# A change to a kernel

A Trainium2 kernel in Tile for eight cores. Each change is traced through the code before it is run; then its result is given, and at the end why.

## The inputs

From the reference program:

~~~python
kernel_name = 'mk_audio_tower_d1_tok_aud1d512_r4_1fe26c'
~~~

The reference program's inputs, by name, type and shape, before any split over the cores:

~~~text
x: bfloat16 [64, 5000]
L0_tok_weight: bfloat16 [16, 5000, 128]
L0_tok_bias: bfloat16 [16, 128]
L0_tok_mask: bfloat16 [5000, 128]
L0_attn_gamma: bfloat16 [128]
L0_attn_w_qkv: bfloat16 [128, 1536]
L0_attn_b_qkv: bfloat16 [1536]
L0_attn_w_a: bfloat16 [128, 512]
L0_attn_b_a: bfloat16 [512]
L0_attn_w_out: bfloat16 [512, 128]
L0_attn_b_out: bfloat16 [128]
L0_ffn_Ws: bfloat16 [128, 8]
L0_ffn_bs: bfloat16 [8]
L0_ffn_W1: bfloat16 [8, 128, 512]
L0_ffn_b1: bfloat16 [8, 512]
L0_ffn_W2: bfloat16 [8, 512, 128]
L0_ffn_b2: bfloat16 [8, 128]
~~~

## The kernel

This version passes the check below.

~~~python
import concourse.bass as bass
import concourse.tile as tile
from concourse import mybir
from concourse.masks import make_identity
BF = mybir.dt.bfloat16
F32 = mybir.dt.float32
U32 = mybir.dt.uint32
ALU = mybir.AluOpType
ACTF = mybir.ActivationFunctionType
PSUM = bass.MemoryType.PSUM
NOSYNC = mybir.DependencyClass.NoSync
ALL = [list(range(8))]
G8 = ("core_a", "core_b", "hbm")
CH = 5
NQ = 125
QA = 112
E = 16
B = 64
T = 128
GROUPS = (2, 2, 3, 3, 2, 1, 1, 1, 1)
BANKS = ((0, 8), (8, 14), (14, 16))
def input_shard_spec():
    return {
        "x": (None, G8),
        "L0_tok_weight": (None, G8, None),
        "L0_tok_mask": (G8, None),
    }
def after(tc, dma, inst, why, cls=mybir.DependencyClass.Sync):
    tc.add_manual_dep(dma.ins, inst.ins.name,
                      mybir.DependencyInfo(cls, mybir.DependencyReason.DATA), reason=why)
def kernel(tc, ins, outs):
    nc = tc.nc
    x, W, mask = ins["x"], ins["L0_tok_weight"], ins["L0_tok_mask"]
    out = outs[0]
    W1, W2 = ins["L0_ffn_W1"], ins["L0_ffn_W2"]
    flat = "p a b -> p (a b)"
    with tc.sbuf_pool(name="sb", bufs=1) as sb, tc.tile_pool(name="ps", bufs=1, space=PSUM) as ps:
        wz = sb.tile([128, 512], BF, name="wz")
        nc.vector.memset(wz[:], 0.0)
        nwarm = [0]
        def keep_warm(n, tag):
            if n:
                nwarm[0] += 1
                wp = ps.tile([128, 512], F32, name=f"wp{nwarm[0]}", tag=tag)
                for _ in range(n):
                    nc.tensor.matmul(wp[:], wz[:, :128], wz[:], start=True, stop=True)
        with tc.manual_schedule(engines={mybir.EngineType.PE, mybir.EngineType.DVE, mybir.EngineType.Activation, mybir.EngineType.SP}):
            wv = W[:, :, :].rearrange("e (q c) p -> q e (c p)", c=CH)
            mview = mask[:, :].rearrange("(q c) p -> q (c p)", c=CH)
            wt = sb.tile([128, E, CH * 128], BF, name="wt")
            mk = sb.tile([128, CH * 128], BF, name="mk")
            xs = sb.tile([B, NQ * CH], BF, name="xs")
            nc.scalar.dma_start(out=xs[:], in_=x[:, :])
            nc.sync.dma_start(out=mk[:QA], in_=mview[:QA])
            nc.scalar.dma_start(out=mk[QA:NQ], in_=mview[QA:])
            nc.sync.dma_start(out=wt[:QA, 0:2], in_=wv[:QA, 0:2])
            nc.scalar.dma_start(out=wt[QA:NQ, 0:4], in_=wv[QA:, 0:4])
            nc.sync.dma_start(out=wt[:QA, 2:4], in_=wv[:QA, 2:4])
            nc.scalar.dma_start(out=wt[QA:NQ, 4:], in_=wv[QA:, 4:])
            nc.scalar.preload_act_table_set("natural_log_exp_and_others")
            e0 = 0
            for n in GROUPS:
                if e0 >= 4:
                    nc.sync.dma_start(out=wt[:QA, e0:e0 + n], in_=wv[:QA, e0:e0 + n])
                e0 += n
            wa = sb.tile([128, 512], BF, name="wa")
            nc.sync.dma_start(out=wa[:], in_=ins["L0_attn_w_a"][:, :])
            wqkv = sb.tile([128, 1536], BF, name="wqkv")
            nc.sync.dma_start(out=wqkv[:], in_=ins["L0_attn_w_qkv"][:, :])
            ident = sb.tile([128, 128], BF, name="ident")
            make_identity(nc, ident[:])
            ones = sb.tile([1, 128], BF, name="ones")
            nc.vector.memset(ones[:], 1.0)
            sel = sb.tile([E, 8, E], BF, name="sel")
            nc.gpsimd.tensor_copy(out=sel[:], in_=ident[:E, :E].unsqueeze(1).to_broadcast([E, 8, E]))
            cen = sb.tile([128, 128], BF, name="cen")
            cen_i = nc.gpsimd.tensor_scalar(out=cen[:], in0=ident[:], scalar1=-1.0 / 128.0, scalar2=None, op0=ALU.add)
            tb = sb.tile([E, 128], BF, name="tb")
            after(tc, nc.gpsimd.dma_start(out=tb[:], in_=ins["L0_tok_bias"][:, :]), cen_i, 'issue order', NOSYNC)
            rows = sb.tile([1, 1536 + 512 + 128 + 8 + 128], BF, name="rows")
            off = {}
            o = 0
            for nm, n in (("L0_attn_b_qkv", 1536), ("L0_attn_b_a", 512), ("L0_attn_b_out", 128),
                          ("L0_ffn_bs", 8), ("L0_attn_gamma", 128)):
                after(tc, nc.gpsimd.dma_start(out=rows[:, o:o + n], in_=ins[nm][:].unsqueeze(0)), cen_i, 'issue order', NOSYNC)
                off[nm] = o
                o += n
            def row(nm, a, n):
                return rows[:, off[nm] + a:off[nm] + a + n]
            wsr = sb.tile([128, 8], BF, name="wsr")
            after(tc, nc.gpsimd.dma_start(out=wsr[:], in_=ins["L0_ffn_Ws"][:, :]), cen_i, 'issue order', NOSYNC)
            b1 = sb.tile([8, 512], BF, name="b1")
            after(tc, nc.gpsimd.dma_start(out=b1[:], in_=ins["L0_ffn_b1"][:, :]), cen_i, 'issue order', NOSYNC)
            b2 = sb.tile([8, 128], BF, name="b2")
            after(tc, nc.gpsimd.dma_start(out=b2[:], in_=ins["L0_ffn_b2"][:, :]), cen_i, 'issue order', NOSYNC)
            avg = sb.tile([128, 128], BF, name="avg")
            nc.vector.memset(avg[:], 1.0 / 128.0)
            tiny = sb.tile([128, 1], F32, name="tiny")
            nc.vector.memset(tiny[:], 1e-36)
            epsb = sb.tile([128, 1], F32, name="epsb")
            nc.vector.memset(epsb[:], 1e-5)
            tri = sb.tile([128, 8, 16], BF, name="tri")
            nc.vector.memset(tri[:], 1.0)
            nc.gpsimd.affine_select(out=tri[:], in_=tri[:], compare_op=ALU.is_ge, fill=0.0, base=0,
                                    pattern=[[16, 8], [1, 16]], channel_multiplier=-1)
            nc.gpsimd.affine_select(out=tri[:], in_=tri[:], compare_op=ALU.is_ge, fill=0.0, base=0,
                                    pattern=[[-16, 8], [0, 16]], channel_multiplier=1)
            cm = sb.tile([128, 64], BF, name="cm")
            trif = tri[:].rearrange(flat)
            for g in range(2):
                nc.gpsimd.tensor_copy(out=cm[g * 64:(g + 1) * 64], in_=trif[g * 64:(g + 1) * 64, g * 64:(g + 1) * 64])
            io8 = sb.tile([128, 8], F32, name="io8")
            nc.gpsimd.iota(io8[:], pattern=[[1, 8]], base=0, channel_multiplier=0,
                           allow_small_or_imprecise_dtypes=True)
            onesq = sb.tile([128, 128], BF, name="onesq")
            nc.vector.memset(onesq[:], 1.0)
            pk = sb.tile([8, 2], F32, name="pk")
            nc.gpsimd.tensor_tensor(out=pk[:], in0=ident[:8, 0:2], in1=ident[:8, 2:4], op=ALU.add)
            nc.gpsimd.tensor_tensor(out=pk[:], in0=pk[:], in1=ident[:8, 4:6], op=ALU.add)
            nc.gpsimd.tensor_tensor(out=pk[:], in0=pk[:], in1=ident[:8, 6:8], op=ALU.add)
            dia = sb.tile([128, 8, 128], BF, name="dia")
            for e in range(8):
                nc.scalar.activation(out=dia[:, e], in_=ident[:], func=ACTF.Copy, scale=float(e + 1), bias=-1.0)
            keep_warm(5, "b7")
            xtp = ps.tile([128, CH, B], BF, name="xtp", tag="b0")
            xv = xs[:].rearrange("b (q c) -> b c q", c=CH)
            for c in range(CH):
                nc.tensor.transpose(xtp[:NQ, c], xv[:, c], ident[:B, :B])
            xt = sb.tile([128, CH, B], BF, name="xt")
            nc.vector.tensor_copy(out=xt[:NQ], in_=xtp[:NQ])
            keep_warm(5, "b7")
            hp = [ps.tile([128, b - a, B], F32, name=f"hp{i}", tag=t)
                  for i, ((a, b), t) in enumerate(zip(BANKS, ("b1", "b2", "b3")))]
            mine = sb.tile([128, B, E], BF, name="mine")
            recv = sb.tile([128, 8 * T], BF, name="recv")
            e0 = 0
            bk = 0
            for gi, n in enumerate(GROUPS):
                wm = sb.tile([128, n, CH * 128], BF, name=f"wm{gi}")
                nc.vector.tensor_tensor(out=wm[:NQ], in0=wt[:NQ, e0:e0 + n],
                                        in1=mk[:NQ].unsqueeze(1).to_broadcast([NQ, n, CH * 128]), op=ALU.mult)
                for k in range(n):
                    e = e0 + k
                    a, b = BANKS[bk]
                    for c in range(CH):
                        nc.tensor.matmul(hp[bk][:, e - a], wm[:NQ, k, c * 128:(c + 1) * 128], xt[:NQ, c],
                                         start=(e == a and c == 0), stop=(e == b - 1 and c == CH - 1),
                                         skip_group_check=True)
                    if e == b - 1:
                        dst = mine[:, :, a:b].rearrange("p b e -> p e b")
                        if bk < 2:
                            nc.scalar.copy(out=dst, in_=hp[bk][:])
                        else:
                            nc.vector.tensor_copy(out=dst, in_=hp[bk][:])
                        bk += 1
                e0 += n
                keep_warm((1, 2, 2, 1, 0, 0, 0, 0, 0)[gi], "b7")
            with tc.collective(replica_groups=ALL, shared_outs=[recv[:]], sems=1) as cc:
                (rs,) = cc.sems
                inc = cc.remote_dma_broadcast_einops(recv[:], mine[:].rearrange("p b e -> p (b e)"), remote_sem=rs,
                                                     rearrange="R p (S t) -> S p (R t)")
                cc.wait_inc(rs, inc, acquire=[recv[:]])
            bt = sb.tile([128, 128], BF, name="bt")
            btp = ps.tile([128, 128], F32, name="btp", tag="b5")
            nc.tensor.matmul(btp[:], tb[:], sel[:].rearrange("k a b -> k (a b)"), start=True, stop=True)
            nc.scalar.copy(out=bt[:], in_=btp[:])
            gp = ps.tile([128, 17], F32, name="gp", tag="b0")
            nc.tensor.matmul(gp[:, 0:1], row("L0_attn_gamma", 0, 128), ones[:, :1], start=True, stop=False,
                             skip_group_check=True)
            nc.tensor.matmul(gp[:, 1:9], ones[:], row("L0_ffn_bs", 0, 8), start=False, stop=False, skip_group_check=True)
            nc.tensor.matmul(gp[:, 9:17], cen[:], wsr[:], start=False, stop=True, skip_group_check=True)
            gps = sb.tile([128, 17], F32, name="gps")
            nc.scalar.copy(out=gps[:], in_=gp[:, 0:17])
            gam = gps[:, 0:1]
            bsb = gps[:, 1:9]
            wsc = gps[:, 9:17]
            qp = ps.tile([128, 4, 128], F32, name="qp", tag="b3")
            kp = ps.tile([128, 4, 128], F32, name="kp", tag="b4")
            vp = ps.tile([128, 512], F32, name="vp", tag="b6")
            az = ps.tile([128, 512], F32, name="az", tag="b1")
            nc.tensor.matmul(vp[:], ones[:], row("L0_attn_b_qkv", 1024, 512), start=True, stop=False)
            for c in range(4):
                nc.tensor.matmul(kp[:, c], row("L0_attn_b_qkv", 512 + c * 128, 128), ones[:], start=(c == 0), stop=False,
                                 skip_group_check=True)
            nc.tensor.matmul(az[:], ones[:], row("L0_attn_b_a", 0, 512), start=True, stop=False)
            for c in range(4):
                nc.tensor.matmul(qp[:, c], row("L0_attn_b_qkv", c * 128, 128), ones[:], start=(c == 0), stop=False,
                                 skip_group_check=True)
            keep_warm(3, "b7")
            blocks = [bt[:]] + [recv[:, r * T:(r + 1) * T] for r in range(8)]
            hc = ps.tile([128, 128], F32, name="hc", tag="b5")
            for i, blk in enumerate(blocks):
                red = nc.tensor.matmul(hc[:], cen[:], blk, start=(i == 0), stop=(i == 8))
            sq = sb.tile([128, 128], BF, name="sq")
            nc.scalar.activation(out=sq[:], in_=hc[:], func=ACTF.Square)
            gh = sb.tile([128, 128], F32, name="gh")
            nc.vector.tensor_scalar(out=gh[:], in0=hc[:], scalar1=gam, scalar2=None, op0=ALU.mult)
            keep_warm(1, "b7")
            var = ps.tile([128, 128], F32, name="var", tag="b0")
            nc.tensor.matmul(var[:], avg[:], sq[:], start=True, stop=True)
            lv = sb.tile([128, 128], F32, name="lv")
            nc.scalar.activation(out=lv[:], in_=var[:], func=ACTF.Ln, bias=tiny[:])
            sbc = sb.tile([128, 128], F32, name="sbc")
            nc.scalar.activation(out=sbc[:], in_=lv[:], func=ACTF.Exp, scale=-0.5)
            xT = sb.tile([128, 128], BF, name="xT")
            nc.vector.scalar_tensor_tensor(out=xT[:], in0=sbc[:], scalar=(1e-5 * 1e-24 / 128.0) ** -0.5, in1=gh[:],
                                           op0=ALU.min, op1=ALU.mult)
            keep_warm(3, "b7")
            wo = sb.tile([128, 4, 128], BF, name="wo")
            after(tc, nc.sync.dma_start(out=wo[:], in_=ins["L0_attn_w_out"][:, :].rearrange("(c p) d -> p c d", p=128)),
                  red, "behind the exchange")
            w1 = sb.tile([128, 8, 512], BF, name="w1")
            w2 = sb.tile([128, 8, 4, 128], BF, name="w2")
            w1v = W1[:, :, :].rearrange("e d f -> d e f")
            w2v = W2[:, :, :].rearrange("e (p c) d -> p e c d", c=4)
            for i in range(2):
                after(tc, nc.sync.dma_start(out=w1[:, i * 4:(i + 1) * 4], in_=w1v[:, i * 4:(i + 1) * 4]),
                      red, "behind the exchange")
            for i in range(2):
                after(tc, nc.sync.dma_start(out=w2[:, i * 4:(i + 1) * 4], in_=w2v[:, i * 4:(i + 1) * 4]),
                      red, "behind the exchange")
            nc.tensor.matmul(az[:], xT[:], wa[:], start=False, stop=True)
            for c in range(4):
                nc.tensor.matmul(kp[:, c], wqkv[:, 512 + c * 128:512 + (c + 1) * 128], xT[:], start=False, stop=(c == 3),
                                 skip_group_check=True)
            for c in range(4):
                nc.tensor.matmul(qp[:, c], wqkv[:, c * 128:(c + 1) * 128], xT[:], start=False, stop=(c == 3),
                                 skip_group_check=True)
            u = sb.tile([128, 512], BF, name="u")
            uc = sb.tile([128, 512], BF, name="uc")
            la = sb.tile([128, 512], BF, name="la")
            L = [ps.tile([128, 2, 128], F32, name=f"L{i}", tag=("b2", "b5")[i]) for i in range(2)]
            qb = sb.tile([128, 4, 128], BF, name="qb")
            ac = sb.tile([128, 4, 128], BF, name="ac")
            ai = sb.tile([128, 4, 128], F32, name="ai")
            qs = sb.tile([128, 4, 128], BF, name="qs")
            ks = sb.tile([128, 4, 128], BF, name="ks")
            vs = sb.tile([128, 512], BF, name="vs")
            for i in range(2):
                f = slice(i * 256, (i + 1) * 256)
                nc.scalar.activation(out=u[:, f], in_=az[:, f], func=ACTF.Exp, scale=-1.0)
                nc.vector.tensor_scalar(out=uc[:, f], in0=u[:, f], scalar1=1e10 - 1.0, scalar2=None, op0=ALU.min)
            for i in range(2):
                f = slice(i * 256, (i + 1) * 256)
                nc.scalar.activation(out=la[:, f], in_=uc[:, f], func=ACTF.Ln, bias=1.0)
                for c in (2 * i, 2 * i + 1):
                    nc.tensor.matmul(L[i][:, c % 2], la[:, c * 128:(c + 1) * 128], trif, start=(c % 2 == 0),
                                     stop=(c % 2 == 1), skip_group_check=True)
            nc.vector.tensor_scalar(out=qb[:], in0=qp[:], scalar1=0.125, scalar2=None, op0=ALU.mult)
            nc.tensor.matmul(vp[:], xT[:], wqkv[:, 1024:1536], start=False, stop=True)
            h = ps.tile([128, 128], F32, name="h", tag="b7")
            hT = ps.tile([128, 128], F32, name="hT", tag="b0")
            for i, blk in enumerate(blocks):
                nc.tensor.matmul(h[:], blk, ident[:], start=(i == 0), stop=False, skip_group_check=True)
                nc.tensor.matmul(hT[:], ident[:], blk, start=(i == 0), stop=False, skip_group_check=True)
            nc.tensor.matmul(h[:], ones[:], row("L0_attn_b_out", 0, 128), start=False, stop=False, skip_group_check=True)
            nc.tensor.matmul(hT[:], row("L0_attn_b_out", 0, 128), ones[:], start=False, stop=False, skip_group_check=True)
            for i in range(2):
                s = slice(2 * i, 2 * i + 2)
                nc.scalar.activation(out=ai[:, s], in_=L[i][:], func=ACTF.Exp)
                nc.vector.scalar_tensor_tensor(out=ks[:, s], in0=ai[:, s], scalar=1e8, in1=kp[:, s],
                                               op0=ALU.min, op1=ALU.mult)
                nc.scalar.activation(out=ac[:, s], in_=L[i][:], func=ACTF.Exp, scale=-1.0)
                nc.vector.tensor_tensor(out=qs[:, s], in0=qb[:, s], in1=ac[:, s], op=ALU.mult)
            nc.scalar.copy(out=vs[:], in_=vp[:])
            cmv = cm[:].unsqueeze(1).to_broadcast([128, 4, 64])
            at = []
            for par in range(2):
                s = ps.tile([128, 4, 64], F32, name=f"s{par}", tag=("b1", "b2")[par])
                lo = par * 64
                for c in range(4):
                    for g in range(2):
                        tk = slice(g * 64, (g + 1) * 64)
                        nc.tensor.matmul(s[tk, c], ks[lo:lo + 64, c, tk], qs[lo:lo + 64, c, tk], start=True, stop=True)
                a = sb.tile([128, 4, 64], BF, name=f"at{par}")
                nc.vector.tensor_tensor(out=a[:], in0=s[:], in1=cmv, op=ALU.mult)
                at.append(a)
            keep_warm(1, "b6")
            os_ = sb.tile([128, 4, 128], BF, name="os_")
            for g in range(2):
                tk = slice(g * 64, (g + 1) * 64)
                op_ = ps.tile([128, 4, 64], F32, name=f"op{g}", tag=f"b{3 + g}")
                for c in range(4):
                    for par in range(2):
                        hd = 2 * c + par
                        nc.tensor.matmul(op_[par * 64:(par + 1) * 64, c], vs[tk, hd * 64:(hd + 1) * 64], at[par][tk, c],
                                         start=True, stop=True)
                if g == 0:
                    nc.scalar.copy(out=os_[:, :, tk], in_=op_[:])
                else:
                    nc.vector.tensor_copy(out=os_[:, :, tk], in_=op_[:])
            keep_warm(1, "b6")
            for c in range(4):
                nc.tensor.matmul(h[:], os_[:, c], wo[:, c], start=False, stop=(c == 3), skip_group_check=True)
            for c in range(4):
                nc.tensor.matmul(hT[:], wo[:, c], os_[:, c], start=False, stop=(c == 3), skip_group_check=True)
            st2 = sb.tile([128, 6], F32, name="st2")
            mv2 = sb.tile([128, 2], F32, name="mv2")
            nc.vector.bn_stats(out=st2[:], in_=h[:])
            nc.vector.bn_aggr(out=mv2[:], in_=st2[:])
            ln2 = sb.tile([128, 1], F32, name="ln2")
            rs2 = sb.tile([128, 1], F32, name="rs2")
            hh = sb.tile([128, 128], F32, name="hh")
            nc.scalar.copy(out=hh[:], in_=hT[:])
            nc.scalar.activation(out=ln2[:], in_=mv2[:, 1:2], func=ACTF.Ln, bias=epsb[:])
            nc.scalar.activation(out=rs2[:], in_=ln2[:], func=ACTF.Exp, scale=-0.5)
            rl = ps.tile([128, 8], F32, name="rl", tag="b5")
            nc.tensor.matmul(rl[:], hh[:], wsc, start=True, stop=True)
            keep_warm(2, "b6")
            lgs = sb.tile([128, 8], F32, name="lgs")
            nc.vector.scalar_tensor_tensor(out=lgs[:], in0=rl[:], scalar=rs2[:], in1=bsb, op0=ALU.mult, op1=ALU.add)
            m8 = sb.tile([128, 8], F32, name="m8")
            nc.vector.max(out=m8[:], in_=lgs[:])
            i8 = sb.tile([128, 8], U32, name="i8")
            nc.vector.max_index(out=i8[:], in_max=m8[:], in_values=lgs[:])
            idf = sb.tile([128, 1], F32, name="idf")
            nc.vector.tensor_copy(out=idf[:], in_=i8[:, 0:1])
            nmr = sb.tile([128, 1], F32, name="nmr")
            nc.gpsimd.tensor_scalar(out=nmr[:], in0=mv2[:, 0:1], scalar1=rs2[:], scalar2=-1.0, op0=ALU.mult, op1=ALU.mult)
            x2 = sb.tile([128, 128], BF, name="x2")
            nc.scalar.activation(out=x2[:], in_=h[:], func=ACTF.Identity, scale=rs2[:], bias=nmr[:])
            nc.scalar.preload_act_table(ACTF.Gelu)
            keep_warm(4, "b6")
            D = sb.tile([128, 8, 128], BF, name="D")
            xm = sb.tile([128, 8, 128], BF, name="xm")
            xmps = []
            for i in range(4):
                ee = slice(i * 2, (i + 1) * 2)
                nc.vector.tensor_scalar(out=D[:, ee], in0=dia[:, ee], scalar1=idf[:], scalar2=None, op0=ALU.is_equal)
                xmp = ps.tile([128, 256], F32, name=f"xmp{i}", tag=f"b{1 + i}")
                nc.tensor.matmul(xmp[:], x2[:], D[:, ee].rearrange(flat), start=True, stop=True)
                xmps.append(xmp)
            ohb = sb.tile([128, 8], BF, name="ohb")
            nc.gpsimd.tensor_scalar(out=ohb[:], in0=io8[:], scalar1=idf[:], scalar2=None, op0=ALU.is_equal)
            ohp = ps.tile([8, 128], BF, name="ohp", tag="b0")
            ohT = sb.tile([8, 128], BF, name="ohT")
            ohk = sb.tile([8, 2, 128], BF, name="ohk")
            obp = ps.tile([128, 4, 128], F32, name="obp", tag="b5")
            Dp = D[:].rearrange("p (q k) t -> p k q t", k=2)
            for k in range(2):
                nc.tensor.matmul(obp[:], onesq[:], Dp[:, k], start=(k == 0), stop=(k == 1))
            for i in (0, 1, 3, 2):
                ee = slice(i * 2, (i + 1) * 2)
                if i % 2 == 0:
                    nc.vector.tensor_copy(out=xm[:, ee].rearrange(flat), in_=xmps[i][:])
                else:
                    nc.scalar.copy(out=xm[:, ee].rearrange(flat), in_=xmps[i][:])
            nc.tensor.transpose(ohp[:], ohb[:], ident[:])
            nc.vector.tensor_copy(out=ohT[:], in_=ohp[:])
            for k in range(2):
                nc.vector.tensor_scalar(out=ohk[:, k], in0=ohT[:], scalar1=pk[:, k:k + 1], scalar2=None, op0=ALU.mult)
            obc = sb.tile([128, 4, 128], BF, name="obc")
            nc.scalar.copy(out=obc[:], in_=obp[:])
            zs = [ps.tile([128, 128], F32, name=f"z{c}", tag=f"b{(6, 0, 1, 2)[c]}") for c in range(4)]
            gts = []
            def up(c, es):
                for e in es:
                    nc.tensor.matmul(zs[c][:], w1[:, e, bass.ds(c, 128, step=4)], xm[:, e], start=(e == 0), stop=(e == 7),
                                     skip_group_check=True)
            for i in range(2):
                for c in range(4):
                    up(c, (2 * i, 2 * i + 1))
            for c in range(4):
                nc.tensor.matmul(zs[c][:], b1[:, bass.ds(c, 128, step=4)], ohT[:], start=False, stop=False,
                                 skip_group_check=True)
            y = ps.tile([128, 256], F32, name="y", tag="b3")
            for k in range(2):
                nc.tensor.matmul(y[:, k * 128:(k + 1) * 128], ohk[:, k], b2[:], start=(k == 0), stop=False,
                                 skip_group_check=True)
            sh = sb.tile([128, 8], F32, name="sh")
            nc.vector.tensor_scalar(out=sh[:], in0=lgs[:], scalar1=m8[:, 0:1], scalar2=None, op0=ALU.subtract)
            th = sb.tile([128, 8], F32, name="th")
            nc.scalar.activation(out=th[:], in_=sh[:], func=ACTF.Tanh, scale=0.5)
            den = sb.tile([128, 8], F32, name="den")
            nc.vector.tensor_scalar(out=den[:], in0=th[:], scalar1=-1.0, scalar2=1.0, op0=ALU.mult, op1=ALU.add)
            rden = sb.tile([128, 8], F32, name="rden")
            nc.vector.reciprocal(out=rden[:], in_=den[:])
            ex = sb.tile([128, 8], F32, name="ex")
            nc.vector.scalar_tensor_tensor(out=ex[:], in0=th[:], scalar=1.0, in1=rden[:], op0=ALU.add, op1=ALU.mult)
            ssum = sb.tile([128, 1], F32, name="ssum")
            nc.vector.tensor_reduce(out=ssum[:], in_=ex[:], axis=mybir.AxisListType.X, op=ALU.add)
            pm = sb.tile([128, 1], F32, name="pm")
            nc.vector.reciprocal(out=pm[:], in_=ssum[:])
            h2s = sb.tile([128, 128], F32, name="h2s")
            nc.scalar.copy(out=h2s[:], in_=h[:])
            pp = sb.tile([128, 2], F32, name="pp")
            ohv = ohb[:].rearrange("p (q k) -> p k q", k=2)
            nc.vector.tensor_reduce(out=pp[:], in_=ohv, axis=mybir.AxisListType.X, op=ALU.add)
            nc.vector.tensor_scalar(out=pp[:], in0=pp[:], scalar1=pm[:], scalar2=None, op0=ALU.mult)
            for c in range(4):
                up(c, range(4, 8))
                gt_ = sb.tile([128, 128], BF, name=f"g{c}")
                nc.scalar.activation(out=gt_[:], in_=zs[c][:], func=ACTF.Gelu)
                gm = sb.tile([128, 4, 128], BF, name=f"gm{c}")
                nc.vector.tensor_tensor(out=gm[:], in0=obc[:], in1=gt_[:].unsqueeze(1).to_broadcast([128, 4, 128]),
                                        op=ALU.mult)
                gts.append(gm)
            for c in range(4):
                for q in range(4):
                    nc.tensor.matmul(y[:], gts[c][:, q], w2[:, 2 * q:2 * q + 2, c], start=False, stop=(c == 3 and q == 3),
                                     skip_group_check=True)
            ya = sb.tile([128, 128], F32, name="ya")
            nc.vector.scalar_tensor_tensor(out=ya[:], in0=y[:, 0:128], scalar=pp[:, 0:1], in1=h2s[:], op0=ALU.mult, op1=ALU.add)
            fin = sb.tile([128, 128], BF, name="fin")
            nc.vector.scalar_tensor_tensor(out=fin[:], in0=y[:, 128:256], scalar=pp[:, 1:2], in1=ya[:], op0=ALU.mult, op1=ALU.add)
            allr = sb.tile([128, 8 * 128], BF, name="allr")
            with tc.collective(replica_groups=ALL, shared_outs=[allr[:]], sems=1) as cc:
                (rs,) = cc.sems
                inc = cc.remote_dma_broadcast_einops(allr[:], fin[:], remote_sem=rs,
                                                     repeat="R (a b) p -> S (R a) (b p)", sizes={"b": 8})
                cc.wait_inc(rs, inc, acquire=[allr[:]])
            nc.sync.dma_start(out=out[:, :, :].rearrange("b e p -> (b e p)").rearrange("(q f) -> q f", q=128), in_=allr[:])
~~~

## The check

Each version is built for the chip and then run in the instruction-level simulator with its race detector on. The run must end, and the outputs must be finite and agree with the reference within bounds. A version can fail by a data race, a semaphore race, a deadlock, NaN or inf, wrong values, a read of memory that it has not written, or a refusal by the build. The simulator fills memory that was never written with NaN and refuses most reads of bytes that still belong to an earlier tile. Tile gives a tile its slot at its first write; tiles of one tag take their slots in the order in which the code first writes them, while other ready work may be reordered; a deadlock over slots is found when the kernel is built.

## Change 1, to the kernel above

~~~diff
--- before.py
+++ after.py
@@ -89,10 +89,12 @@
                 return rows[:, off[nm] + a:off[nm] + a + n]
             wsr = sb.tile([128, 8], BF, name="wsr")
             after(tc, nc.gpsimd.dma_start(out=wsr[:], in_=ins["L0_ffn_Ws"][:, :]), cen_i, 'issue order', NOSYNC)
-            b1 = sb.tile([8, 512], BF, name="b1")
-            after(tc, nc.gpsimd.dma_start(out=b1[:], in_=ins["L0_ffn_b1"][:, :]), cen_i, 'issue order', NOSYNC)
-            b2 = sb.tile([8, 128], BF, name="b2")
-            after(tc, nc.gpsimd.dma_start(out=b2[:], in_=ins["L0_ffn_b2"][:, :]), cen_i, 'issue order', NOSYNC)
+            b1 = sb.tile([128, 512], BF, name="b1")
+            nc.vector.memset(b1[:], 0.0)
+            after(tc, nc.gpsimd.dma_start(out=b1[:8], in_=ins["L0_ffn_b1"][:, :]), cen_i, 'issue order', NOSYNC)
+            b2 = sb.tile([128, 128], BF, name="b2")
+            nc.vector.memset(b2[:], 0.0)
+            after(tc, nc.gpsimd.dma_start(out=b2[:8], in_=ins["L0_ffn_b2"][:, :]), cen_i, 'issue order', NOSYNC)
             avg = sb.tile([128, 128], BF, name="avg")
             nc.vector.memset(avg[:], 1.0 / 128.0)
             tiny = sb.tile([128, 1], F32, name="tiny")
@@ -109,6 +111,10 @@
             trif = tri[:].rearrange(flat)
             for g in range(2):
                 nc.gpsimd.tensor_copy(out=cm[g * 64:(g + 1) * 64], in_=trif[g * 64:(g + 1) * 64, g * 64:(g + 1) * 64])
+            ohT = sb.tile([128, 128], BF, name="ohT")
+            nc.vector.memset(ohT[:], 0.0)
+            ohk = sb.tile([128, 2, 128], BF, name="ohk")
+            nc.vector.memset(ohk[:], 0.0)
             io8 = sb.tile([128, 8], F32, name="io8")
             nc.gpsimd.iota(io8[:], pattern=[[1, 8]], base=0, channel_multiplier=0,
                            allow_small_or_imprecise_dtypes=True)
@@ -182,30 +188,38 @@
             for c in range(4):
                 nc.tensor.matmul(kp[:, c], row("L0_attn_b_qkv", 512 + c * 128, 128), ones[:], start=(c == 0), stop=False,
                                  skip_group_check=True)
-            nc.tensor.matmul(az[:], ones[:], row("L0_attn_b_a", 0, 512), start=True, stop=False)
+            nc.tensor.matmul(az[:], ones[:], row("L0_attn_b_a", 0, 512), start=True, stop=False, skip_group_check=True)
             for c in range(4):
                 nc.tensor.matmul(qp[:, c], row("L0_attn_b_qkv", c * 128, 128), ones[:], start=(c == 0), stop=False,
                                  skip_group_check=True)
-            keep_warm(3, "b7")
+            h = ps.tile([128, 128], F32, name="h", tag="b7")
+            hT = ps.tile([128, 128], F32, name="hT", tag="b0")
+            nc.tensor.matmul(h[:], ones[:], row("L0_attn_b_out", 0, 128), start=True, stop=False, skip_group_check=True)
+            nc.tensor.matmul(hT[:], row("L0_attn_b_out", 0, 128), ones[:], start=True, stop=False, skip_group_check=True)
+            keep_warm(3, "b2")
             blocks = [bt[:]] + [recv[:, r * T:(r + 1) * T] for r in range(8)]
-            hc = ps.tile([128, 128], F32, name="hc", tag="b5")
+            hv = ps.tile([128, 2, 128], F32, name="hv", tag="b5")
+            hc, var = hv[:, 0], hv[:, 1]
+            def residual(bs):
+                for i in bs:
+                    nc.tensor.matmul(h[:], blocks[i], ident[:], start=False, stop=False, skip_group_check=True)
+                    nc.tensor.matmul(hT[:], ident[:], blocks[i], start=False, stop=False, skip_group_check=True)
             for i, blk in enumerate(blocks):
-                red = nc.tensor.matmul(hc[:], cen[:], blk, start=(i == 0), stop=(i == 8))
+                red = nc.tensor.matmul(hc, cen[:], blk, start=(i == 0), stop=(i == 8))
             sq = sb.tile([128, 128], BF, name="sq")
-            nc.scalar.activation(out=sq[:], in_=hc[:], func=ACTF.Square)
+            nc.scalar.activation(out=sq[:], in_=hc, func=ACTF.Square)
             gh = sb.tile([128, 128], F32, name="gh")
-            nc.vector.tensor_scalar(out=gh[:], in0=hc[:], scalar1=gam, scalar2=None, op0=ALU.mult)
-            keep_warm(1, "b7")
-            var = ps.tile([128, 128], F32, name="var", tag="b0")
-            nc.tensor.matmul(var[:], avg[:], sq[:], start=True, stop=True)
+            nc.vector.tensor_scalar(out=gh[:], in0=hc, scalar1=gam, scalar2=None, op0=ALU.mult)
+            residual(range(0, 2))
+            nc.tensor.matmul(var, avg[:], sq[:], start=True, stop=True)
             lv = sb.tile([128, 128], F32, name="lv")
-            nc.scalar.activation(out=lv[:], in_=var[:], func=ACTF.Ln, bias=tiny[:])
+            nc.scalar.activation(out=lv[:], in_=var, func=ACTF.Ln, bias=tiny[:])
             sbc = sb.tile([128, 128], F32, name="sbc")
             nc.scalar.activation(out=sbc[:], in_=lv[:], func=ACTF.Exp, scale=-0.5)
             xT = sb.tile([128, 128], BF, name="xT")
             nc.vector.scalar_tensor_tensor(out=xT[:], in0=sbc[:], scalar=(1e-5 * 1e-24 / 128.0) ** -0.5, in1=gh[:],
                                            op0=ALU.min, op1=ALU.mult)
-            keep_warm(3, "b7")
+            residual(range(2, 9))
             wo = sb.tile([128, 4, 128], BF, name="wo")
             after(tc, nc.sync.dma_start(out=wo[:], in_=ins["L0_attn_w_out"][:, :].rearrange("(c p) d -> p c d", p=128)),
                   red, "behind the exchange")
@@ -219,7 +233,9 @@
             for i in range(2):
                 after(tc, nc.sync.dma_start(out=w2[:, i * 4:(i + 1) * 4], in_=w2v[:, i * 4:(i + 1) * 4]),
                       red, "behind the exchange")
-            nc.tensor.matmul(az[:], xT[:], wa[:], start=False, stop=True)
+            for i in range(2):
+                f = slice(i * 256, (i + 1) * 256)
+                nc.tensor.matmul(az[:, f], xT[:], wa[:, f], start=False, stop=True, skip_group_check=True)
             for c in range(4):
                 nc.tensor.matmul(kp[:, c], wqkv[:, 512 + c * 128:512 + (c + 1) * 128], xT[:], start=False, stop=(c == 3),
                                  skip_group_check=True)
@@ -248,13 +264,6 @@
                                      stop=(c % 2 == 1), skip_group_check=True)
             nc.vector.tensor_scalar(out=qb[:], in0=qp[:], scalar1=0.125, scalar2=None, op0=ALU.mult)
             nc.tensor.matmul(vp[:], xT[:], wqkv[:, 1024:1536], start=False, stop=True)
-            h = ps.tile([128, 128], F32, name="h", tag="b7")
-            hT = ps.tile([128, 128], F32, name="hT", tag="b0")
-            for i, blk in enumerate(blocks):
-                nc.tensor.matmul(h[:], blk, ident[:], start=(i == 0), stop=False, skip_group_check=True)
-                nc.tensor.matmul(hT[:], ident[:], blk, start=(i == 0), stop=False, skip_group_check=True)
-            nc.tensor.matmul(h[:], ones[:], row("L0_attn_b_out", 0, 128), start=False, stop=False, skip_group_check=True)
-            nc.tensor.matmul(hT[:], row("L0_attn_b_out", 0, 128), ones[:], start=False, stop=False, skip_group_check=True)
             for i in range(2):
                 s = slice(2 * i, 2 * i + 2)
                 nc.scalar.activation(out=ai[:, s], in_=L[i][:], func=ACTF.Exp)
@@ -263,18 +272,21 @@
                 nc.scalar.activation(out=ac[:, s], in_=L[i][:], func=ACTF.Exp, scale=-1.0)
                 nc.vector.tensor_tensor(out=qs[:, s], in0=qb[:, s], in1=ac[:, s], op=ALU.mult)
             nc.scalar.copy(out=vs[:], in_=vp[:])
-            cmv = cm[:].unsqueeze(1).to_broadcast([128, 4, 64])
-            at = []
-            for par in range(2):
-                s = ps.tile([128, 4, 64], F32, name=f"s{par}", tag=("b1", "b2")[par])
-                lo = par * 64
-                for c in range(4):
-                    for g in range(2):
-                        tk = slice(g * 64, (g + 1) * 64)
-                        nc.tensor.matmul(s[tk, c], ks[lo:lo + 64, c, tk], qs[lo:lo + 64, c, tk], start=True, stop=True)
-                a = sb.tile([128, 4, 64], BF, name=f"at{par}")
-                nc.vector.tensor_tensor(out=a[:], in0=s[:], in1=cmv, op=ALU.mult)
-                at.append(a)
+            cmv = cm[:].unsqueeze(1).to_broadcast([128, 2, 64])
+            keep_warm(2, "b5")
+            sc_ = [ps.tile([128, 4, 64], F32, name=f"s{par}", tag=("b1", "b2")[par]) for par in range(2)]
+            at = [sb.tile([128, 4, 64], BF, name=f"at{par}") for par in range(2)]
+            for i in range(2):
+                cc_ = slice(2 * i, 2 * i + 2)
+                for c in (2 * i, 2 * i + 1):
+                    for par in range(2):
+                        lo = par * 64
+                        for g in range(2):
+                            tk = slice(g * 64, (g + 1) * 64)
+                            nc.tensor.matmul(sc_[par][tk, c], ks[lo:lo + 64, c, tk], qs[lo:lo + 64, c, tk],
+                                             start=True, stop=True)
+                for par in range(2):
+                    nc.vector.tensor_tensor(out=at[par][:, cc_], in0=sc_[par][:, cc_], in1=cmv, op=ALU.mult)
             keep_warm(1, "b6")
             os_ = sb.tile([128, 4, 128], BF, name="os_")
             for g in range(2):
@@ -306,7 +318,6 @@
             nc.scalar.activation(out=rs2[:], in_=ln2[:], func=ACTF.Exp, scale=-0.5)
             rl = ps.tile([128, 8], F32, name="rl", tag="b5")
             nc.tensor.matmul(rl[:], hh[:], wsc, start=True, stop=True)
-            keep_warm(2, "b6")
             lgs = sb.tile([128, 8], F32, name="lgs")
             nc.vector.scalar_tensor_tensor(out=lgs[:], in0=rl[:], scalar=rs2[:], in1=bsb, op0=ALU.mult, op1=ALU.add)
             m8 = sb.tile([128, 8], F32, name="m8")
@@ -333,33 +344,33 @@
             ohb = sb.tile([128, 8], BF, name="ohb")
             nc.gpsimd.tensor_scalar(out=ohb[:], in0=io8[:], scalar1=idf[:], scalar2=None, op0=ALU.is_equal)
             ohp = ps.tile([8, 128], BF, name="ohp", tag="b0")
-            ohT = sb.tile([8, 128], BF, name="ohT")
-            ohk = sb.tile([8, 2, 128], BF, name="ohk")
-            obp = ps.tile([128, 4, 128], F32, name="obp", tag="b5")
-            Dp = D[:].rearrange("p (q k) t -> p k q t", k=2)
-            for k in range(2):
-                nc.tensor.matmul(obp[:], onesq[:], Dp[:, k], start=(k == 0), stop=(k == 1))
             for i in (0, 1, 3, 2):
                 ee = slice(i * 2, (i + 1) * 2)
                 if i % 2 == 0:
                     nc.vector.tensor_copy(out=xm[:, ee].rearrange(flat), in_=xmps[i][:])
                 else:
                     nc.scalar.copy(out=xm[:, ee].rearrange(flat), in_=xmps[i][:])
-            nc.tensor.transpose(ohp[:], ohb[:], ident[:])
-            nc.vector.tensor_copy(out=ohT[:], in_=ohp[:])
-            for k in range(2):
-                nc.vector.tensor_scalar(out=ohk[:, k], in0=ohT[:], scalar1=pk[:, k:k + 1], scalar2=None, op0=ALU.mult)
-            obc = sb.tile([128, 4, 128], BF, name="obc")
-            nc.scalar.copy(out=obc[:], in_=obp[:])
             zs = [ps.tile([128, 128], F32, name=f"z{c}", tag=f"b{(6, 0, 1, 2)[c]}") for c in range(4)]
             gts = []
             def up(c, es):
                 for e in es:
                     nc.tensor.matmul(zs[c][:], w1[:, e, bass.ds(c, 128, step=4)], xm[:, e], start=(e == 0), stop=(e == 7),
                                      skip_group_check=True)
-            for i in range(2):
-                for c in range(4):
-                    up(c, (2 * i, 2 * i + 1))
+            for c in range(4):
+                up(c, (0, 1))
+            Dq = sb.tile([128, 4, 128], BF, name="Dq")
+            Dp = D[:].rearrange("p (q k) t -> p k q t", k=2)
+            nc.vector.tensor_tensor(out=Dq[:], in0=Dp[:, 0], in1=Dp[:, 1], op=ALU.add)
+            obp = ps.tile([128, 4, 128], F32, name="obp", tag="b5")
+            nc.tensor.transpose(ohp[:], ohb[:], ident[:])
+            nc.vector.tensor_copy(out=ohT[:8], in_=ohp[:])
+            for k in range(2):
+                nc.vector.tensor_scalar(out=ohk[:8, k], in0=ohT[:8], scalar1=pk[:, k:k + 1], scalar2=None, op0=ALU.mult)
+            for c in range(4):
+                up(c, (2, 3))
+            nc.tensor.matmul(obp[:], onesq[:], Dq[:].rearrange(flat), start=True, stop=True)
+            obc = sb.tile([128, 4, 128], BF, name="obc")
+            nc.scalar.copy(out=obc[:], in_=obp[:])
             for c in range(4):
                 nc.tensor.matmul(zs[c][:], b1[:, bass.ds(c, 128, step=4)], ohT[:], start=False, stop=False,
                                  skip_group_check=True)
~~~

### Trace

1. Hunks in order.
- `b1`, `b2` grow to 128 partitions: a memset by `nc.vector`, then a DMA into `[:8]`.
- `ohT`, `ohk` are allocated early with 128 partitions and zeroed.
- The `az` seed gains `skip_group_check`. `h` (b7) and `hT` (b0) are first written early, by the `L0_attn_b_out` seeds. `keep_warm(3)` moves to b2.
- `hc` and `var` become halves of `hv` (b5); `residual` adds blocks 0-1, then 2-8.
- The `az` product is split into two column halves, and the old `h`/`hT` block goes.
- `keep_warm(2, "b5")` is added; the scores `s0`, `s1` (b1, b2) are masked in halves, with `cmv` now [128, 2, 64].
- `keep_warm(2, "b6")` after `rl` is removed.
- In the expert part, `ohp` (b0) keeps its `tile()` line but its transpose moves below the first `up` calls; `Dq` is new; `obp` (b5) comes from one matmul; the writes go to `ohT[:8]` and `ohk[:8, k]`.

2. Wide biases. Are partitions 8-127 ever unwritten? `nc.vector.memset(b1[:], 0.0)` covers all 128 partitions and the DMA fills `b1[:8]`; the write-after-write dependency orders the two. `ohT` and `ohk` get the same memset and later `[:8]` writes. The contraction then has K = 128 with zeros in 120 rows on both sides, so the sums are unchanged. Both operands start at partition 0. Closed.

3. Early `h` and `hT`. b0 is written in the order `xtp`, `gp`, `hT`. `gp` is last read by `nc.scalar.copy(out=gps[:], ...)`, which needs only the three `gp` matmuls, so `hT`'s seed can start. b7 holds warm tiles with no reader, then `h`. Each seed has start=True and each bank holds that one group, so blocks 0-8 and later the four `wo` products add to it. The old code started with block 0 and added the bias last; the set of addends is the same. Is `keep_warm(3, "b2")` blocked? The previous b2 tile is `hp[1]`, read by a ScalarE copy into `mine` before the exchange; that is done without this instruction. The next b2 tile is `L[0]`. Closed.

4. `hv`. `hc` finishes at i = 8 and is read by Square and by `gh`. `var`'s start=True clears has_written over the bank, and the Trainium skill's PSUM page says that clears bits, not data; `hc` receives no further matmul, so nothing is lost. `gh` may still be reading `hc` when PE writes `var` in the same bank: they are the same tile, and the language serialises a same-bank pair of two engines within a tensor. `gh` depends on `hc` and `gam` only, so that wait ends. Closed.

5. `az` halves. Columns 0-255 and 256-511 each accumulate with start=False onto the seed, whose bits are set on all 512 columns. `u[:, f]` reads afterwards. Correct.

6. Attention. b5 order: `btp`, `hv`, `L1`, the warm tile, `rl`, `obp`. The warm tile waits for the `ac` activation at i = 1 that reads `L[1]`. That ScalarE queue position has before it only work on `L[0]`, `L[1]`, `az` and `vp`-independent lines, all fed by earlier PE instructions. The wait ends. Scores: i = 0 writes c = 0, 1 and masks `[:, 0:2]`; i = 1 writes c = 2, 3 and masks `[:, 2:4]`. Each matmul is start=True and single, so clearing bits harms no partial sum. `at[par]` is complete at all four c before the `op_` matmuls. `cmv` matches the [128, 2, 64] operand. Closed.

7. `Dq`. D columns viewed as (q k): Dq[:, q] = D[:, 2q] + D[:, 2q+1], both bf16, and the matmul with `onesq` gives what the two accumulated matmuls gave. `idf` matches at most one expert, so the entries stay `ident` values. The free size is 512, one bank. Closed.

8. Tag b0 in the expert part. The pool has bufs=1, so b0 is one slot. The tiles after `hT` are `ohp` and `z1`, since zs tags are `(6, 0, 1, 2)[c]`. Which is written first? In the passing code `nc.tensor.transpose(ohp[:], ohb[:], ident[:])` precedes every `up`, so b0 goes `hT`, `ohp`, `z1`, and `z1` waits only for the copy to `ohT`. In the change the lines run:
- `up(c, (0, 1))` for c = 0..3, where c = 1, e = 0 writes `zs[1]` with start=True;
- then `nc.tensor.transpose(ohp[:], ...)`.
The slot is given at the first write, so the earlier `tile()` line of `ohp` does not hold it. b0 therefore goes `hT`, `z1`, `ohp`.

9. Can `ohp` get the slot? c = 0 writes z0 in b6; c = 1 takes b0 once `hh` has copied `hT`; c = 2 and 3 take b1 and b2 once `xmp0` and `xmp1` are copied to `xm`. Then the transpose needs b0, so `z1` must be released, which follows all of its accessors. Those after `up(1, (0, 1))` are: `up(1, (2, 3))`, the `b1`/`ohT` matmul into `zs[1]`, `up(1, range(4, 8))` and the Gelu that reads `zs[1][:]`. PE is in `manual_schedule`, and each of these matmuls comes after the transpose on PE's queue.

10. Is there a second way round? Even with PE free to reorder, the matmul `nc.tensor.matmul(zs[c][:], b1[...], ohT[:], ...)` at c = 1 reads `ohT`, whose last write before it is `nc.vector.tensor_copy(out=ohT[:8], in_=ohp[:])`, which reads `ohp`. So `ohp` waits for the release of `z1`, `z1` waits for its bias matmul, that matmul waits for `ohT`, and `ohT` waits for `ohp`. The cycle closes on data alone.

11. Remaining tags. b6: `vp`, the warm tiles, `z0`; the last warm tile has no reader. b3: `hp2`, `qp`, `op0`, `xmp2`, `y`; `xmp2` is copied by DVE before the transpose line, so `y` would be free. b5: `rl` is read by `lgs`, so `obp` would be free. No second cycle, and no earlier value fault.

12. Weighing. The one fault is the circular wait on the single slot of b0 between `z1` and `ohp`. It holds on every schedule and is met when the kernel is built, before any value exists. The forecast is a deadlock.

Verdict before the run: it deadlocks (chance of passing: 3 in 100).

### Result

The version deadlocked.

~~~text
concourse.bass_interp.DeadlockException: Deadlock detected!
Tile ohp_555 (needed by I-575, InstMatmult from kernel.py::365) is waiting for a slot of tag 'b0' of pool 'ps' (bufs=1); all of that tag's slots are held by z1_561.
If the tiles on a line above must be live at the same time, raise bufs= for their tag or give some of them another tag.
Core 0, ins I-576, InstTensorCopy from kernel.py::366 deadlocked waiting for instruction I-575, InstMatmult from kernel.py::365 to complete in instruction I-576
Core 0, ins I-577, InstTensorScalarPtr from kernel.py::368 deadlocked waiting for instruction I-576, InstTensorCopy from kernel.py::366 to complete in instruction I-577
Core 0, ins I-578, InstTensorScalarPtr from kernel.py::368 deadlocked waiting for instruction I-576, InstTensorCopy from kernel.py::366 to complete in instruction I-578
Core 0, ins I-578, InstTensorScalarPtr from kernel.py::368 deadlocked waiting for instruction I-577, InstTensorScalarPtr from kernel.py::368 to start in instruction I-578
Core 0, ins I-579, InstMatmult from kernel.py::357 deadlocked waiting for instruction I-575, InstMatmult from kernel.py::365 to start in instruction I-579
Core 0, ins I-580, InstMatmult from kernel.py::357 deadlocked waiting for instruction I-579, InstMatmult from kernel.py::357 to start in instruction I-580
Core 0, ins I-581, InstMatmult from kernel.py::357 deadlocked waiting for instruction I-580, InstMatmult from kernel.py::357 to start in instruction I-581
Core 0, ins I-584, InstMatmult from kernel.py::357 deadlocked waiting for instruction I-583, InstMatmult 
~~~

## Trying a fix

Steps 8 to 10 found this fault: `ohp_555`, needed by I-575 on line 365, waits for the one b0 slot held by `z1_561`. A repair can part the two tiles; tag b5 does so, since `rl` is finished and `obp` is first written later.

~~~diff
--- before.py
+++ after.py
@@ -344,5 +344,5 @@
             ohb = sb.tile([128, 8], BF, name="ohb")
             nc.gpsimd.tensor_scalar(out=ohb[:], in0=io8[:], scalar1=idf[:], scalar2=None, op0=ALU.is_equal)
-            ohp = ps.tile([8, 128], BF, name="ohp", tag="b0")
+            ohp = ps.tile([8, 128], BF, name="ohp", tag="b5")
             for i in (0, 1, 3, 2):
                 ee = slice(i * 2, (i + 1) * 2)
~~~

On b5 the first writes run `rl`, `ohp`, `obp`. `rl` is released by `lgs`, before `idf` and `ohb` exist; `ohp` by the copy into `ohT[:8]`, which waits for nothing on `obp`. On b0 `z1` follows `hT` with no tile behind it. The slot count stays at eight banks. The remaining risk is a fault that the deadlock hid in the early seeds, the shared `hv` bank or the split scores; each was traced without a fault. Chance of passing: 91 in 100.

The patched version passed the check.

The run confirms that parting `ohp` and `z1` ends the deadlock, with the rest of change 1 kept; the patched version was not run on a chip. The patch cures the fault. It gives up one overlap: `obp`'s matmul now also waits for the copy that reads `ohp`. Moving the transpose back above the first `up` calls would mend it too, at the price of that part of the change. No hunk was tested alone.

## Why change 1 failed

The rule that decides the case comes from the check's text: a tile gets its slot at its first write, not at its `tile()` line. Before the change, the transpose and its copy into `ohT` came ahead of the first `up`, so `z1` merely followed `ohp` on the single b0 slot.

On a chip. The build stops while the instructions are being ordered, so no program exists and nothing reaches a chip.

The trace in hindsight. Step 8 decided it by ordering b0 by first writes instead of by `tile()` lines; steps 9 and 10 then closed the ring through PE order and through `ohT`. The message confirms the slot, its holder and the waiting transpose; the data ring through the bias matmul is not in the printed part and rests on the code.

Step 3, "added the bias last", is false: in the old code four `wo` matmuls into each of `h` and `hT` follow the bias. The conclusion, the same set of addends, stands.

The patched version keeps the wide biases, the early seeds, `hv`, the `az` halves, the split scores and `Dq`, and passes with them together, as steps 2 to 7 expected.

To carry over. When a change moves the first write of a tile past the first write of another tile of its tag, list the tag's tiles by first write again. Where the displaced tile must wait for a slot, check that no accessor of the tile whose release it needs waits for the displaced tile in turn, through data or through the order of its engine's queue.
